# A change to a kernel

A Trainium2 kernel in raw Bass. Each change is traced through the code before it is run; then its result is given, and at the end why.

## The inputs

From the reference program:

~~~python
kernel_name = 'mk_gps_d2_gnn_r16_9a1049'
~~~

The reference program's inputs, by name, type and shape:

~~~text
x: float32 [3125, 256]
src: int32 [100000]
dst: int32 [100000]
edge_attr_128: float32 [100000, 128]
edge_type_8: int32 [100000]
node_type_4: int32 [3125]
L0_gnn_Wn: float32 [256, 256]
L0_gnn_bn: float32 [256]
L0_gnn_We: float32 [256, 128]
L0_gnn_be: float32 [256]
L0_gnn_attn: float32 [1, 1, 256]
L0_mix_w_qkv: float32 [768, 256, 5]
L0_mix_bn_gamma: float32 [768]
L0_mix_bn_beta: float32 [768]
L0_mix_w_dw: float32 [768, 1, 5]
L0_mix_w_pw: float32 [768, 32, 1]
L0_mix_w_res: float32 [256, 512, 1]
L0_mix_b_res: float32 [256]
L0_ffn_gate_w: float32 [256, 16]
L0_ffn_gate_b: float32 [16]
L0_ffn_w1: float32 [16, 256, 512]
L0_ffn_b1: float32 [16, 512]
L0_ffn_w2: float32 [16, 512, 256]
L0_ffn_b2: float32 [16, 256]
L0_ffn_gamma: float32 [256]
L0_ffn_beta: float32 [256]
L1_gnn_k_linears: float32 [4, 256, 256]
L1_gnn_q_linears: float32 [4, 256, 256]
L1_gnn_v_linears: float32 [4, 256, 256]
L1_gnn_a_linears: float32 [4, 256, 256]
L1_gnn_relation_att: float32 [8, 4, 64, 64]
L1_gnn_relation_msg: float32 [8, 4, 64, 64]
L1_gnn_relation_pri: float32 [8, 4]
L1_gnn_skip: float32 [4]
L1_mix_w_norm1: float32 [256]
L1_mix_w_qkv: float32 [256, 768]
L1_mix_w_out: float32 [256, 256]
L1_mix_b_out: float32 [256]
L1_mix_w_norm2: float32 [256]
L1_ffn_Wg: float32 [256, 8]
L1_ffn_bg: float32 [8]
L1_ffn_W1: float32 [8, 256, 512]
L1_ffn_b1: float32 [8, 512]
L1_ffn_W2: float32 [8, 512, 256]
L1_ffn_b2: float32 [8, 256]
~~~

## The kernel

This version passes the check below. Parts that the changes do not touch are left out, as marked.

~~~python
from contextlib import ExitStack
import math
import numpy as np
import concourse.bass as bass
from concourse import mybir
F32 = mybir.dt.float32
I32 = mybir.dt.int32
U32 = mybir.dt.uint32
BF16 = mybir.dt.bfloat16
ALU = mybir.AluOpType
ACT = mybir.ActivationFunctionType
X_AX = mybir.AxisListType.X
N = 3125
P = 125
NT = 25
D = 256
E = 100000
C = 784
EP = 128 * C
QC = C // 4
NTI = EP // 512
# ... lines 22 to 27 stand in the diff
MX = float(np.float32(0.99999))
T0 = float(0.5 * math.log((1.0 + MX) / (1.0 - MX)))
BLK = [(500 * b, min(500, N - 500 * b)) for b in range(7)]
class Eng:
    def __init__(self, engine, sem):
        self.engine, self.sem, self.n, self.seen = engine, sem, 0, {}
    def wait(self, *tokens):
        for t in tokens:
            if t is None:
                continue
            if isinstance(t, list):
                self.wait(*t)
                continue
            s, v = t
            if self.seen.get(id(s), 0) < v:
                self.seen[id(s)] = v
                self.engine.wait_ge(s, v)
    def op(self, fn, *tokens):
        self.wait(*tokens)
        self.n += 1
        fn(self.engine).then_inc(self.sem, 1)
        return (self.sem, self.n)
    def chain(self, fns, *tokens):
        t = None
        for k, fn in enumerate(fns):
            t = self.op(fn, t) if k else self.op(fn, *tokens)
        return t
    def do(self, fn, *tokens):
        self.wait(*tokens)
        fn(self.engine)
    @property
    def now(self):
        return (self.sem, self.n)
class Chan:
    def __init__(self, sem):
        self.sem, self.n = sem, 0
    def dma(self, eng, out, in_, *tokens):
        eng.wait(*tokens)
        self.n += 16
        eng.engine.dma_start(out, in_).then_inc(self.sem, 16)
        return (self.sem, self.n)
    def dma125(self, eng, out, in_, *tokens):
        self.dma(eng, out[0:112], in_[0:112], *tokens)
        return self.dma(eng, out[112:P], in_[112:P])
    @property
    def now(self):
        return (self.sem, self.n)
class Ring:
    def __init__(self, bufs):
        self.bufs, self.free, self.k = bufs, [None] * len(bufs), 0
    def take(self):
        i = self.k % len(self.bufs)
        self.k += 1
        return i, self.bufs[i], self.free[i]
def build(nc, I, out):
    ctx = ExitStack()
    with ctx:
        nsem = [0]
        def sem():
            nsem[0] += 1
            return ctx.enter_context(nc.semaphore(f"s{nsem[0]}"))
        V, A, T, G, S = (Eng(e, sem()) for e in (nc.vector, nc.scalar, nc.tensor, nc.gpsimd, nc.sync))
        ENG = [V, A, T, G, S]
        chans = []
        def chan():
            chans.append(Chan(sem()))
            return chans[-1]
        def barrier():
            every = [e.now for e in ENG if e.n] + [c.now for c in chans if c.n]
            for e in ENG:
                e.wait(every)
        WIDE = 52800
        mem = ctx.enter_context(nc.sbuf_tensor("mem", [128, WIDE], F32))
        bank = [ctx.enter_context(nc.psum_tensor(f"bank{i}", [128, 512], F32)) for i in range(8)]
        class Arena:
            def __init__(self, at):
                self.at = at
            def get(self, *dims, parts=128, dt=None):
                n = int(np.prod(dims))
                v = mem[0:parts, self.at:self.at + n]
                self.at += n
                assert self.at <= WIDE, self.at
                if dt is not None:
                    v = v.bitcast(dt)
                if len(dims) == 2:
                    v = v.rearrange("p (a b) -> p a b", b=dims[1])
                if len(dims) == 3:
                    v = v.rearrange("p (a b c) -> p a b c", b=dims[1], c=dims[2])
                return v
        def dram(name, shape, dt=F32):
            return nc.dram_tensor(name, shape, dt).ap()
        hp_d = dram("hp_d", [N, RW])
        hs_d = dram("hs_d", [EP, RW])
        rec0_d = dram("rec0_d", [EP, 2])
        rec1_d = dram("rec1_d", [EP, 5])
# ... lines 123 to 129 stand in the diff
        def bc(ap, axis, n):
            v = ap.unsqueeze(axis)
            shape = list(v.shape)
            shape[axis] = n
            return v.to_broadcast(shape)
        def rowb(ap, off, n, parts=128):
            return bass.AP(ap.tensor, off, [[0, parts], [1, n]])
        top = Arena(0)
        ident = top.get(128)
        iota = top.get(128)
        blk = top.get(128)
        tri = top.get(128)
        hm4 = top.get(4)
        ones = top.get(128)
        JV = top.get(NS)
# ... lines 145 to 150 stand in the diff
        st = top.get(NT, 6, parts=P)
        rstd = top.get(NT, parts=P)
        BASE = top.at
# ... lines 154 to 160 stand in the diff
            ts = [V.op(lambda e, t=t: e.bn_stats(st[:, t, :], src[:, t, :]), *tokens) for t in range(NT)]
            for t in range(NT):
                tk = V.op(lambda e, t=t: e.bn_aggr(mv[:, t, :], st[:, t, :]), ts[t])
            tk = V.op(lambda e: e.tensor_scalar(rstd, mv[:, :, 1], eps, None, ALU.add), tk)
            tk = A.op(lambda e: e.activation(rstd, rstd, ACT.Sqrt), tk)
# ... lines 166 to 174 left out
        srcI = s2.get(C, dt=I32)
# ... lines 176 to 183 left out
        sm = [s2.get(NT, parts=P) for _ in range(5)]
        s2_own = Arena(s2.at)
        dstI = Pt.bitcast(I32)
# ... lines 187 to 201 left out
        XTb = [s1.get(2, P) for _ in range(3)]
# ... lines 203 to 210 left out
        tk = V.op(lambda e: e.tensor_copy(attnCB, bc(attnC, 2, 128)), c_1.now)
# ... lines 212 to 217 left out
        rx, rt, rp = Ring(XNb), Ring(XTb), Ring(HPb)
        tone = [V.op(lambda e, b=b: e.memset(b, 1.0)) for b in HPb][-1]
        rb = Ring(bank[0:3])
        rm = Ring(bank[3:6])
        c_hp = [chan() for _ in HPb]
        xns, xts = {}, {}
# ... lines 224 to 227 left out
        def turn(t):
            ix, xn, t1 = xns.pop(t)
            ib, b, fb = rb.take()
            T.wait(c_in.now, fb, t1)
            for k in range(2):
                tp = T.op(lambda e: e.transpose(b[:, k * P:(k + 1) * P], xn[:, 128 * k:128 * k + 128], ident[0:P, 0:P]))
            rx.free[ix] = tp
            it, xt, ft = rt.take()
            rb.free[ib] = t3 = A.op(lambda e: e.activation(xt, b[:, 0:2 * P].rearrange("p (k n) -> p k n", k=2), ACT.Copy),
                                    tp, ft)
            xts[t] = (it, xt, t3)
# ... lines 239 to 264 left out
        def pass1():
# ... lines 266 to 272 left out
            for k in range(QC):
                i, g, fg = rg.take()
                G.wait(fg)
                for c in range(4):
                    cg[i].n += 16
                    G.do(lambda e, g=g, c=c, k=k, s=cg[i].sem: e.indirect_dma_start(
                        out=g[:, c, :], out_offset=None, in_=hp_d,
                        in_offset=bass.IndirectOffsetOnAxis(ap=srcI[:, 4 * k + c:4 * k + c + 1], axis=0)).then_inc(s, 16))
# ... lines 281 to 287 left out
        def edge_logits():
# ... lines 289 to 306 left out
            for k in range(C // 8):
                if k + 1 < C // 8:
                    load(k + 1)
                i, b, tin = got.pop(k)
                t1 = V.op(lambda e: e.tensor_tensor(b, b, bc(wB[:, 0:128], 1, 8), ALU.mult), tin)
                re.free[i] = V.op(lambda e: e.tensor_reduce(tt[:, 8 * k:8 * k + 8], b, X_AX, ALU.add), t1)
                yield
        mown = Arena(own.at)
        def mixer0():
# ... lines 316 to 322 left out
            bmv = mown.get(6, 2)
            bsc = mown.get(6)
            bbi = mown.get(6)
            wcf = Wc.rearrange("p k o -> p (k o)")
# ... lines 327 to 337 stand in the diff
            junk = VF[0:P, 0, 0:D]
            H0b = [VF[0:P, q, 0:D] for q in range(1, 4)]
            nmr = sm[4]
# ... lines 341 to 346 left out
            tk = V.chain([
# ... lines 348 to 353 left out
            tk = A.op(lambda e: e.activation(r, r, ACT.Ln), tk)
            tk = V.chain([
# ... lines 356 to 395 left out
            T.wait(tHQ)
# ... lines 397 to 447 left out
            for b, (l0, n) in enumerate(BLK):
                tb = TT[:, :, l0:l0 + n]
                T.wait(fnorm)
# ... lines 451 to 456 left out
                T.wait(fnorm)
# ... lines 458 to 490 left out
                for m0 in range(0, n, P):
                    tile = (l0 + m0) // P
                    i, ps, f = rf.take()
                    T.wait(f, ta, tv, c_m.now)
# ... lines 495 to 540 left out
        def softmax(z, ex, dst, ar, heads, tok):
# ... lines 542 to 576 left out
            for h in range(heads):
                zh, eh = z(h), ex(h)
                t1 = V.op(lambda e, zh=zh: e.tensor_tensor_scan(fw, pf, zh, 0.0, ALU.add, ALU.max), t, tpb, tlast)
# ... lines 580 to 582 left out
                tp = T.op(lambda e: e.transpose(cat[0:1, 128:256], bw[:, 0:1], ident), t2)
# ... lines 584 to 595 left out
                tv = V.chain([
# ... lines 597 to 600 left out
                    lambda e: e.tensor_scalar(uu, dst, dst[:, C - 1:C], -BIG, ALU.not_equal, ALU.mult),
                    lambda e: e.scalar_tensor_tensor(fw, uu, cols[:, 1:2], fw, ALU.add, ALU.max),
                    lambda e, zh=zh: e.tensor_tensor(fw, zh, fw, ALU.subtract),
# ... lines 604 to 609 stand in the diff
        zz = s3.get(C)
        t = V.chain([
            lambda e: e.tensor_tensor(zz, Pt, tt, ALU.add),
# ... lines 613 to 620 left out
        cnt = s3.get(NT - 1)
        GJ = s3.get(NT - 1)
        GI = s3.get(NT - 1, dt=I32)
        jn = s3.get(NT - 1)
# ... lines 625 to 632 stand in the diff
        tm = T.op(lambda e: e.matmul(bank[2][:, 0:NT - 1], ones, cnt, start=True, stop=True), tk)
        tk = V.chain([
            lambda e: e.tensor_copy(GI, bank[2][:, 0:NT - 1]),
            lambda e: e.tensor_scalar(GI, GI, 9, None, ALU.arith_shift_right),
# ... lines 637 to 648 left out
            lambda e: e.tensor_scalar(gs, gs, float(NTI), None, ALU.add),
            lambda e: e.tensor_tensor(gs[:, 0:NS - 1], gs[:, 0:NS - 1], SAME[:, 1:NS], ALU.mult),
            lambda e: e.memset(gs[:, NS - 1:NS], 0.0),
            lambda e: e.tensor_tensor(gs, gs, TJ, ALU.add),
# ... lines 653 to 659 stand in the diff
            qbuf = [ar.get(4, nrec) for _ in range(nb)]
            mbuf = [ar.get(4, P) for _ in range(3)]
            dl = [ar.get(4) for _ in range(3)]
            rr, rq, rm, rdl = Ring(rbuf), Ring(qbuf), Ring(mbuf), Ring(dl)
# ... lines 664 to 670 left out
            def add(g):
                ps, w, tm, ip = pend.pop(g)
# ... lines 673 to 676 left out
            for g in range(NS):
                i, rb_, fr = rr.take()
                _, qb_, _ = rq.take()
                S.wait(fr)
                cr[i].n += 32
                def load(e, g=g, rb_=rb_, qb_=qb_, s=cr[i].sem):
# ... lines 683 to 685 left out
                    e.dma_start(qb_.rearrange("p i f -> p (i f)"),
                                q_v[bass.ds(t, 1), :, :].rearrange("a p c -> (a p) c")).then_inc(s, 16)
# ... lines 688 to 695 left out
                T.wait(tv, tin, fp)
# ... lines 697 to 707 left out
        s3 = Arena(BASE)
# ... lines 709 to 721 left out
        for m in range(NT):
            t1 = V.op(lambda e, m=m: e.tensor_scalar(acc0[:, m, 0:D], acc0[:, m, 0:D], den[:, m:m + 1], 0.0,
# ... lines 724 to 726 left out
        def experts(ar, NE, y, wall, b2, gw, gb, func, weighted):
            nsl = (2 * N + NE * 127) // 128
            acc = ar.get(NT, D, parts=P)
            wb_ = [ar.get(WROW) for _ in range(5)]
            xb = [ar.get(2, D) for _ in range(4)]
# ... lines 732 to 737 left out
            gwc = ar.get(2, NE)
            gbB = ar.get(NE)
            lg = ar.get(NT, NE, parts=P)
            gate = ar.get(NT, NE, parts=P)
# ... lines 742 to 750 stand in the diff
            wa = ar.get(NT, parts=P)
# ... lines 752 to 762 stand in the diff
            cs.dma(A, b2r[0:NE, :], b2)
            cs.dma(A, gwc, gw.rearrange("(k p) n -> p k n", p=128))
# ... lines 765 to 781 stand in the diff
            for t in range(NT):
                tk1 = V.op(lambda e, t=t: e.max(mx[:, t, :], lg[:, t, :]), tk)
            for t in range(NT):
                tk1 = V.op(lambda e, t=t: e.max_index(mi[:, t, :], mx[:, t, :], lg[:, t, :]), tk1)
            io = bc(iota[0:P, 0:NE], 1, NT)
            tc = V.chain([
                lambda e: e.tensor_copy(mf, mi),
                lambda e: e.tensor_tensor(oh1, io, bc(mf[:, :, 0], 2, NE), ALU.is_equal),
# ... lines 790 to 818 stand in the diff
                lambda e: e.tensor_reduce(sl[:, 1, :], cm, X_AX, ALU.add),
                lambda e: e.tensor_copy(slI, sl),
            ], ts)
            csc = chan()
            G.wait(tl)
            for t in range(NT):
                for k in range(2):
                    csc.n += 16
                    G.do(lambda e, t=t, k=k: e.indirect_dma_start(
                        out=xs_d, out_offset=bass.IndirectOffsetOnAxis(ap=slI[:, k, t:t + 1], axis=0),
                        in_=y[:, t, :], in_offset=None).then_inc(csc.sem, 16))
            tsc = csc.now
            tg = tl
            if weighted:
                tk = V.op(lambda e: e.tensor_tensor(wb, mx[:, :, 1], mx[:, :, 0], ALU.subtract), tl)
                tk = A.op(lambda e: e.activation(wb, wb, ACT.Exp), tk)
# ... lines 835 to 841 left out
            tg = V.op(lambda e: e.tensor_tensor(gate, oh1, oh2, ALU.add), tg)
# ... lines 843 to 863 left out
            S.wait(ts)
            xt, wt, got, done = {}, {}, {}, {}
            def fetch(s):
                i, w, f = rw.take()
                S.wait(f)
                reg = S.engine.value_load(esI[0:1, s:s + 1], min_val=0, max_val=NE - 1)
                wt[s] = (i, w, cw[i].dma(S, w, wall[bass.ds(reg, 1), :, :].rearrange("a p c -> (a p) c")))
            def rows(s):
                i, x_, f = rx.take()
                n = min(2, nsl - s)
                got[s] = got[s + 1] = (i, x_, cx[i].dma(S, x_[:, 0:n, :], xs_v[:, s:s + n, :], f, tsc))
            def turn(s):
                i, x_, tin = got.pop(s)
                ib, b, f = rbt.take()
                for k in range(2):
                    tp = T.op(lambda e: e.transpose(b[:, 128 * k:128 * k + 128], x_[:, s % 2, 128 * k:128 * k + 128], ident),
                              tin, f)
                rx.free[i] = tp
                it, x_T, ft = rxT.take()
                rbt.free[ib] = tv = V.op(lambda e: e.tensor_copy(x_T, b[:, 0:256].rearrange("p (k n) -> p k n", k=2)), tp, ft)
                xt[s] = (it, x_T, tv)
# ... lines 885 to 936 left out
            G.wait(ryb.free)
            for t in range(NT):
                i, g, f = rg.take()
                G.wait(f)
                for k in range(2):
                    cg[i].n += 16
                    G.do(lambda e: e.indirect_dma_start(
                        out=g[:, k, :], out_offset=None, in_=ys_d,
                        in_offset=bass.IndirectOffsetOnAxis(ap=slI[:, k, t:t + 1], axis=0)).then_inc(cg[i].sem, 16))
                tv = tacc
                for k, wk in ((0, wa), (1, wb)):
                    if weighted:
                        tv = V.op(lambda e: e.scalar_tensor_tensor(acc[:, t, :], g[:, k, :], wk[:, t:t + 1], acc[:, t, :],
                                                                   ALU.mult, ALU.add), cg[i].now, tv, tg)
                    else:
                        tv = V.op(lambda e: e.tensor_tensor(acc[:, t, :], acc[:, t, :], g[:, k, :], ALU.add), cg[i].now, tv)
# ... lines 953 to 955 left out
        Y = f0.get(NT, D, parts=P)
# ... lines 957 to 961 left out
        ty = ln_apply(Y, X, ln_stats(X, 1e-5))
        T.wait(ty)
# ... lines 964 to 967 left out
        for m in range(NT):
            t1 = V.op(lambda e, m=m: e.tensor_tensor(Y[:, m, :], Y[:, m, :], gam[0:P, :], ALU.mult), tl[m], c_f.now)
            t1 = V.op(lambda e, m=m: e.tensor_tensor(Y[:, m, :], Y[:, m, :], bet[0:P, :], ALU.add), t1)
        t1 = V.op(lambda e: e.tensor_tensor(X, X, Y, ALU.add), t1)
        barrier()
        g1 = Arena(BASE)
# ... lines 974 to 1002 stand in the diff
            lambda e: e.tensor_scalar(f1_, f1_, 32.0, None, ALU.mult),
# ... lines 1004 to 1018 stand in the diff
        c_l = chan()
        for m, name in enumerate(("k_lin", "q_lin", "v_lin")):
            for kc in range(2):
                c_l.dma(A, LW[m][:, kc, :].rearrange("p (t n) -> p t n", t=4),
# ... lines 1023 to 1025 left out
        for m, name in enumerate(("att", "msg")):
            for h in range(4):
                hc, i = h // 2, h % 2
                c_l.dma(A, RA[m][64 * i:64 * i + 64, hc, :].rearrange("p (r o) -> p r o", r=8)[:, :, 64 * i:64 * i + 64],
                        I[name][h], tz)
        tk = V.op(lambda e: e.tensor_scalar(priB, priB, 0.125, None, ALU.mult), c_l.now)
        for hc in range(2):
            tk = V.op(lambda e, hc=hc: e.tensor_tensor(
                RA[0][:, hc, :].rearrange("p (r i d) -> p r i d", r=8, i=2),
# ... lines 1035 to 1126 stand in the diff
        prod = [s6.get(1024)]
        red = [s6.get(16) for _ in range(2)]
        SCg = s6.get(NS, 16)
        JP = s6.get(NS)
# ... lines 1131 to 1134 left out
        def pass2():
            rk, rp, rr, ri, rd, rmt = Ring(kvb), Ring(prod), Ring(red), Ring(kib), Ring(drb), Ring(MTb)
            ci = [chan() for _ in kib]
            cg = [chan() for _ in kvb]
            cs = [chan() for _ in kvb]
# ... lines 1140 to 1149 left out
            inp, kvs, mts, scs = {}, {}, {}, {}
            tsc = None
            def load(g):
                i, ki, f1 = ri.take()
                i2, dr, f2 = rd.take()
                S.wait(f1, f2)
# ... lines 1156 to 1176 left out
            def score(g):
# ... lines 1178 to 1189 left out
                else:
                    ir, r, fr = rr.take()
# ... lines 1192 to 1201 left out
            for g in range(NS):
                if g >= 1:
                    expand(g - 1)
                im, M, fm = rmt.take()
# ... lines 1206 to 1209 left out
                    spread(g + 1)
                ii, ki, i2, dr, tin = inp.pop(g)
                i, kv, f = rk.take()
                G.wait(f, tin)
# ... lines 1214 to 1220 stand in the diff
                if g >= 2:
                    score(g - 2)
                if g >= 4:
# ... lines 1224 to 1233 left out
        def mixer1():
# ... lines 1235 to 1240 left out
            HM = XN
# ... lines 1242 to 1315 left out
            for t in range(NT):
# ... lines 1317 to 1370 left out
                t2 = V.op(lambda e: e.scalar_tensor_tensor(HM[:, t, :], HM[:, t, :], r, wn2[0:P, :], ALU.mult, ALU.mult),
# ... lines 1372 to 1378 left out
        SC = s7.get(C, 4)
        tsc = c_r.dma(S, SC, sc_d[0:EP, :].rearrange("(p c) h -> p c h", p=128))
# ... lines 1381 to 1389 left out
        def make1(M, dd, rb_, qb_, td, tin):
            i, w, f = rvw.take()
            t1 = V.op(lambda e: e.tensor_tensor(M, bc(iota[:, 0:P], 1, 4), bc(dd, 2, P), ALU.is_equal), td)
            t2 = A.op(lambda e: e.activation(w[:, :, D:RW], qb_[:, :, 1:5], ACT.Copy), tin, f)
            tv = G.op(lambda e: e.tensor_tensor(w[:, :, 0:D].rearrange("p i (h d) -> p i h d", h=4),
                                                rb_.rearrange("p i (h d) -> p i h d", h=4),
                                                bc(qb_[:, :, 1:5], 3, 64), ALU.mult), tin, f)
            rvw.free[i] = (T.sem, T.n + 4)
# ... lines 1398 to 1400 left out
        AL = s7.get(2, 1024)
# ... lines 1402 to 1404 left out
        c_a = chan()
# ... lines 1406 to 1409 left out
        ts = A.op(lambda e: e.activation(skB, skB, ACT.Sigmoid), c_a.now)
# ... lines 1411 to 1414 left out
            lambda e: e.reciprocal(den, den),
        ], last)
        rg, rt = Ring(ag), Ring(agT)
# ... lines 1418 to 1450 stand in the diff
        ty = ln_apply(Y, X, ln_stats(X, 1e-5))
        T.wait(ty)
        moe, tmoe = experts(f1, 8, Y, I["f1_w"], I["f1_b2"], I["f1_gw"], I["f1_gb"],
# ... lines 1454 to 1456 left out
        S.wait(c_o.dma125(S, out.rearrange("(t p) d -> p t d", p=P), X, t))
        barrier()
def kernel(**a):
# ... lines 1460 to 1473 left out
    perm = np.array([96 * (b % 8) + 32 * (b // 8) + i for b in range(24) for i in range(32)])
    p = np.arange(128)
    feeds = {
# ... lines 1477 to 1482 stand in the diff
        "c_hm4": (p[:, None] // 32 == np.arange(4)[None, :]).astype(np.float32),
        "c_steps": np.tile(np.arange(NS, dtype=np.float32), (128, 1)),
        "WnT": a["L0_gnn_Wn"].T, "bn": a["L0_gnn_bn"],
# ... lines 1486 to 1513 left out
~~~

## The check

Each version is built for the chip and then run in the instruction-level simulator with its race detector on. The run must end, and the outputs must be finite and agree with the reference within bounds. A version can fail by a data race, a semaphore race, a deadlock, NaN or inf, wrong values, a read of memory that it has not written, or a refusal by the build. The simulator fills memory that was never written with NaN and refuses most reads of bytes that still belong to an earlier tile.

## Change 1, to the kernel above

~~~diff
--- before.py
+++ after.py
@@ -22,6 +22,7 @@
 NS = NTI + NT - 1
 WROW = 2052
 MS = (2 * N + 16 * 127) // 128 * 128
+NTS = (N + 4 * 127) // 128
 RW = 260
 BIG = 1.0e30
 PADN = 4000
@@ -123,7 +124,9 @@
         kvi_d = dram("kvi_d", [EP, 1], I32)
         dst_d = dram("dst_d", [2, EP], BF16)
         sc_d = dram("sc_d", [EP + 512 * NT, 4])
-        kv_d = dram("kv_d", [8 * N, 2 * D])
+        kv_d = dram("kv_d", [8 * (N + 128 * NTS), 2 * D])
+        q3_d = dram("q3_d", [N + 128 * NTS, 3 * D], BF16)
+        rid_d = dram("rid_d", [128 * NTS, 1], I32)
         vs_d = dram("vs_d", [512 * NS, D])
         xs_d = dram("xs_d", [MS, D])
         ys_d = dram("ys_d", [MS, D])
@@ -145,6 +148,12 @@
         REG = top.get(3, NS, dt=I32)
         SAME = top.get(NS)
         pid = top.get(1)
+        mk = top.get(4, NT, parts=P)
+        nid = top.get(NT, parts=P, dt=I32)
+        tslI = top.get(NT, parts=P, dt=I32)
+        tsrI = top.get(NT, parts=P, dt=I32)
+        rid = top.get(NTS, dt=I32)
+        tauI = top.get(NTS, parts=P, dt=I32)
         XAT = top.at
         X = top.get(NT, D, parts=P)
         mv = top.get(NT, 2, parts=P)
@@ -154,7 +163,7 @@
         c_in = chan()
         c_x = chan()
         c_x.dma125(S, X, I["x"].rearrange("(t p) d -> p t d", p=P))
-        for ap, name in ((ident, "c_ident"), (iota, "c_iota"), (blk, "c_blk"), (tri, "c_tri"), (pid, "c_pid"), (hm4, "c_hm4")):
+        for ap, name in ((ident, "c_ident"), (iota, "c_iota"), (blk, "c_blk"), (tri, "c_tri"), (pid, "c_pid"), (nid, "c_nid"), (hm4, "c_hm4")):
             c_in.dma(S, ap, I[name])
         t_ones = V.op(lambda e: e.memset(ones, 1.0))
         def ln_stats(src, eps, *tokens):
@@ -327,11 +336,7 @@
             wres = wcf[:, 0:4 * D].rearrange("p (k n) -> p k n", k=4)
             brB = wcf[:, 4 * D:5 * D]
             wdwC = mown.get(6)
-            ss3 = mown.get(NT, parts=P)
-            ss4 = mown.get(NT, parts=P)
-            f3 = mown.get(NT, parts=P)
-            f4 = mown.get(NT, parts=P)
-            n4 = mown.get(NT, parts=P)
+            ss3, ss4, f3, f4, n4 = sm
             FX = X
             c_m = chan()
             c_m.dma(A, wdwC, I["w_dw"])
@@ -604,6 +609,36 @@
                 ], tm)
                 tlast = A.op(lambda e, eh=eh: e.activation(eh, fw, ACT.Exp), tv)
             return tlast
+        def slots(ar, hot, NE, nsl, groupI, tok):
+            keep = ar.get(NE, NT, parts=P)
+            cum = ar.get(NE, NT, parts=P)
+            slot = ar.get(NE, NT, parts=P)
+            cnt = ar.get(NE, parts=P)
+            cntI = ar.get(NE, parts=P, dt=I32)
+            t0 = ar.get(NE, parts=P)
+            cmp = ar.get(nsl, NE - 1, parts=P)
+            es = ar.get(nsl, parts=P)
+            T.op(lambda e: e.matmul(bank[3][0:P, 0:NT * NE], tri[0:P, 0:P], hot, start=True, stop=True), tok)
+            tm = T.op(lambda e: e.matmul(bank[4][0:P, 0:NT * NE], ones[0:P, 0:P], hot, start=True, stop=True))
+            pre = bank[3][0:P, 0:NT * NE].rearrange("p (e t) -> p e t", t=NT)
+            tot = bank[4][0:P, 0:NT * NE].rearrange("p (e t) -> p e t", t=NT)
+            flat = lambda v: v.rearrange("p e t -> p (e t)")
+            return slot, V.chain([
+                lambda e: e.memset(keep, 1.0),
+                lambda e: e.memset(keep[:, :, 0:1], 0.0),
+                lambda e: e.tensor_tensor_scan(flat(cum), flat(keep), bank[4][0:P, 0:NT * NE], 0.0, ALU.mult, ALU.add),
+                lambda e: e.tensor_scalar(cntI, cum[:, :, NT - 1], 127.0, None, ALU.add),
+                lambda e: e.tensor_scalar(cntI, cntI, 7, None, ALU.arith_shift_right),
+                lambda e: e.tensor_copy(cnt, cntI),
+                lambda e: e.tensor_tensor_scan(t0, ones[0:P, 0:NE], cnt, 0.0, ALU.mult, ALU.add),
+                lambda e: e.tensor_tensor(t0, t0, cnt, ALU.subtract),
+                lambda e: e.tensor_tensor(cmp, bc(t0[:, 1:NE], 1, nsl), bc(iota[0:P, 0:nsl], 2, NE - 1), ALU.is_le),
+                lambda e: e.tensor_reduce(es, cmp, X_AX, ALU.add),
+                lambda e: e.tensor_copy(groupI, es),
+                lambda e: e.tensor_tensor(slot, cum, tot, ALU.subtract),
+                lambda e: e.tensor_tensor(slot, slot, pre, ALU.add),
+                lambda e: e.scalar_tensor_tensor(slot, bc(t0, 2, NT), 128.0, slot, ALU.mult, ALU.add),
+            ], tm)
         s3 = Arena(BASE)
         rec0 = s3.get(C, 2)
         aa = s3.get(C)
@@ -625,8 +660,11 @@
         gs = s3.get(NS)
         cmp = s3.get(NS, NT - 1)
         TJ = s3.get(NS)
+        ntI = s3.get(NT, parts=P, dt=I32)
+        ntF = s3.get(NT, parts=P)
         c_g = chan()
         c_g.dma(S, gs, I["c_steps"])
+        c_g.dma(S, ntI, I["ntype"])
         for j in range(1, NT):
             tk = V.op(lambda e, j=j: e.tensor_scalar(aa, dstF, float(P * j), None, ALU.is_lt, ALU.add,
                                                      accum_out=cnt[:, j - 1:j]), tx, V.now)
@@ -653,7 +691,36 @@
             lambda e: e.tensor_copy(REG[:, 2, :], gs),
         ], tm, c_g.now)
         tstep = tk
+        sm_ = s3.get(4, NT, parts=P)
+        slF = s3.get(NT, parts=P)
+        spare = s3.get(NTS)
+        tk = V.op(lambda e: e.tensor_copy(ntF, ntI), c_g.now)
+        for a in range(4):
+            tk = V.op(lambda e: e.tensor_scalar(mk[:, a, :], ntF, float(a), None, ALU.is_equal), V.now)
+        slot, tk = slots(s3, mk, 4, NTS, tauI, tk)
+        V.chain([
+            lambda e: e.tensor_tensor(sm_, slot, mk, ALU.mult),
+            lambda e: e.tensor_reduce(slF, sm_.rearrange("p e t -> p t e"), X_AX, ALU.add),
+            lambda e: e.tensor_copy(tslI, slF),
+            lambda e: e.tensor_scalar(tsrI, tslI, 7, None, ALU.arith_shift_right),
+            lambda e: e.tensor_copy(ntF, tsrI),
+            lambda e: e.scalar_tensor_tensor(slF, ntF, -128.0, slF, ALU.mult, ALU.add),
+            lambda e: e.scalar_tensor_tensor(slF, slF, float(NTS), ntF, ALU.mult, ALU.add),
+            lambda e: e.tensor_copy(tsrI, slF),
+            lambda e: e.tensor_scalar(spare, ones[:, 0:NTS], pid, float(NTS), ALU.mult, ALU.mult),
+            lambda e: e.tensor_tensor(spare, spare, iota[:, 0:NTS], ALU.add),
+            lambda e: e.tensor_scalar(rid, spare, float(N), None, ALU.add),
+        ], tk)
         barrier()
+        c_rid, c_rids = chan(), chan()
+        rid_v = rid_d.rearrange("(p s) a -> p (s a)", p=128)
+        G.wait(c_rid.dma(A, rid_v, rid))
+        for t in range(NT):
+            c_rids.n += 16
+            G.do(lambda e: e.indirect_dma_start(
+                out=rid_d, out_offset=bass.IndirectOffsetOnAxis(ap=tsrI[:, t:t + 1], axis=0),
+                in_=nid[:, t:t + 1], in_offset=None).then_inc(c_rids.sem, 16))
+        c_rid.dma(A, rid, rid_v, c_rids.now)
         def steps(acc, rows, rec, width, nrec, make, ar, tz, by_step):
             nb = 4
             rbuf = [ar.get(4, width) for _ in range(nb)]
@@ -742,9 +809,6 @@
             oh1 = ar.get(NT, NE, parts=P)
             oh2 = ar.get(NT, NE, parts=P)
             cm = ar.get(NT, NE, parts=P)
-            keep = ar.get(NE, NT, parts=P)
-            cum = ar.get(NE, NT, parts=P)
-            slot = ar.get(NE, NT, parts=P)
             mx = ar.get(NT, 8, parts=P)
             mi = ar.get(NT, 8, parts=P, dt=U32)
             mf = ar.get(NT, 8, parts=P)
@@ -752,11 +816,6 @@
             wb = ar.get(NT, parts=P)
             sl = ar.get(2, NT, parts=P)
             slI = ar.get(2, NT, parts=P, dt=I32)
-            cnt = ar.get(NE, parts=P)
-            cntI = ar.get(NE, parts=P, dt=I32)
-            t0 = ar.get(NE, parts=P)
-            cmp = ar.get(nsl, NE - 1, parts=P)
-            es = ar.get(nsl, parts=P)
             esI = ar.get(nsl, parts=P, dt=I32)
             gT = ar.get(NT, P)
             cs = chan()
@@ -765,17 +824,24 @@
             cs.dma(A, gbB, rowb(gb, 0, NE))
             rt = Ring(bank[0:2])
             ry = Ring(yTb)
-            for t in range(NT):
+            yTs = {}
+            def turn_y(t):
                 i, b, f = rt.take()
                 for k in range(2):
-                    tp = T.op(lambda e, t=t, k=k, b=b: e.transpose(b[:, k * P:(k + 1) * P], y[:, t, 128 * k:128 * k + 128],
-                                                                  ident[0:P, 0:P]), f)
+                    tp = T.op(lambda e: e.transpose(b[:, k * P:(k + 1) * P], y[:, t, 128 * k:128 * k + 128],
+                                                    ident[0:P, 0:P]), f)
                 iy, yT, fy = ry.take()
-                rt.free[i] = ta = A.op(lambda e, yT=yT, b=b: e.activation(
+                rt.free[i] = ta = A.op(lambda e: e.activation(
                     yT, b[:, 0:2 * P].rearrange("p (k n) -> p k n", k=2), ACT.Copy), tp, fy)
+                yTs[t] = (iy, yT, ta)
+            turn_y(0)
+            for t in range(NT):
+                if t + 1 < NT:
+                    turn_y(t + 1)
+                iy, yT, ta = yTs.pop(t)
                 for k in range(2):
-                    tm = T.op(lambda e, t=t, k=k, yT=yT: e.matmul(bank[2][0:P, NE * t:NE * t + NE], yT[:, k, :],
-                                                                 gwc[:, k, :], start=k == 0, stop=k == 1), ta, cs.now)
+                    tm = T.op(lambda e: e.matmul(bank[2][0:P, NE * t:NE * t + NE], yT[:, k, :], gwc[:, k, :],
+                                                 start=k == 0, stop=k == 1), ta, cs.now)
                 ry.free[iy] = tm
             tk = V.op(lambda e: e.tensor_tensor(lg, bank[2][0:P, 0:NT * NE].rearrange("p (t n) -> p t n", n=NE),
                                                 bc(gbB[0:P, :], 1, NT), ALU.add), tm, cs.now)
@@ -790,29 +856,8 @@
                 lambda e: e.tensor_tensor(oh2, io, bc(mf[:, :, 1], 2, NE), ALU.is_equal),
                 lambda e: e.tensor_tensor(cm, oh1, oh2, ALU.add),
             ], tk1)
-            cme = cm.rearrange("p t e -> p e t")
-            T.op(lambda e: e.matmul(bank[3][0:P, 0:NT * NE], tri[0:P, 0:P], cme, start=True, stop=True), tc)
-            tm = T.op(lambda e: e.matmul(bank[4][0:P, 0:NT * NE], ones[0:P, 0:P], cme, start=True, stop=True))
-            pre = bank[3][0:P, 0:NT * NE].rearrange("p (e t) -> p e t", t=NT)
-            tot = bank[4][0:P, 0:NT * NE].rearrange("p (e t) -> p e t", t=NT)
-            flat = lambda v: v.rearrange("p e t -> p (e t)")
-            ts = V.chain([
-                lambda e: e.memset(keep, 1.0),
-                lambda e: e.memset(keep[:, :, 0:1], 0.0),
-                lambda e: e.tensor_tensor_scan(flat(cum), flat(keep), bank[4][0:P, 0:NT * NE], 0.0, ALU.mult, ALU.add),
-                lambda e: e.tensor_scalar(cntI, cum[:, :, NT - 1], 127.0, None, ALU.add),
-                lambda e: e.tensor_scalar(cntI, cntI, 7, None, ALU.arith_shift_right),
-                lambda e: e.tensor_copy(cnt, cntI),
-                lambda e: e.tensor_tensor_scan(t0, ones[0:P, 0:NE], cnt, 0.0, ALU.mult, ALU.add),
-                lambda e: e.tensor_tensor(t0, t0, cnt, ALU.subtract),
-                lambda e: e.tensor_tensor(cmp, bc(t0[:, 1:NE], 1, nsl), bc(iota[0:P, 0:nsl], 2, NE - 1), ALU.is_le),
-                lambda e: e.tensor_reduce(es, cmp, X_AX, ALU.add),
-                lambda e: e.tensor_copy(esI, es),
-            ], tm)
+            slot, ts = slots(ar, cm.rearrange("p t e -> p e t"), NE, nsl, esI, tc)
             tl = V.chain([
-                lambda e: e.tensor_tensor(slot, cum, tot, ALU.subtract),
-                lambda e: e.tensor_tensor(slot, slot, pre, ALU.add),
-                lambda e: e.scalar_tensor_tensor(slot, bc(t0, 2, NT), 128.0, slot, ALU.mult, ALU.add),
                 lambda e: e.tensor_tensor(cm, slot.rearrange("p e t -> p t e"), oh1, ALU.mult),
                 lambda e: e.tensor_reduce(sl[:, 0, :], cm, X_AX, ALU.add),
                 lambda e: e.tensor_tensor(cm, slot.rearrange("p e t -> p t e"), oh2, ALU.mult),
@@ -974,29 +1019,27 @@
         XN = g1.get(NT, D, parts=P)
         dstF = g1.get(C)
         Q3 = g1.get(NT * 3 * D // 2, parts=P, dt=BF16).rearrange("p (t s d) -> p t s d", s=3, d=D)
-        ntI = g1.get(NT, parts=P, dt=I32)
-        ntF = g1.get(NT, parts=P)
-        mk = g1.get(4, NT, parts=P)
         g1_own = g1.at
         s5 = Arena(g1.at)
         tyl = ln_apply(XN, X, ln_stats(X, 1e-5))
-        srcI = s5.get(C, dt=I32)
-        dstI = s5.get(C, dt=I32)
         etI = s5.get(C, dt=I32)
-        f1_, f2_ = s5.get(C), s5.get(C)
         kvI = etI
         dst2 = [s5.get(C // 2, dt=BF16) for _ in range(2)]
-        rest = [s5.get(D, parts=P) for _ in range(2)]
+        rest = [s5.get(D) for _ in range(2)]
+        KVo = [s5.get(8, 512) for _ in range(2)]
+        early = Arena(s5.at - 4096)
+        srcI = early.get(C, dt=I32)
+        dstI = early.get(C, dt=I32)
+        f1_, f2_ = early.get(C), early.get(C)
         c_5 = chan()
         c_5.dma(S, srcI, I["src"])
         c_5.dma(S, dstI, I["dst"])
         c_5.dma(S, etI, I["etype"])
-        c_5.dma(S, ntI, I["ntype"])
         V.chain([
             lambda e: e.tensor_copy(dstF, dstI),
             lambda e: e.tensor_copy(f1_, srcI),
             lambda e: e.tensor_copy(f2_, etI),
-            lambda e: e.scalar_tensor_tensor(f2_, f2_, float(N), f1_, ALU.mult, ALU.add),
+            lambda e: e.scalar_tensor_tensor(f2_, f1_, 8.0, f2_, ALU.mult, ALU.add),
             lambda e: e.tensor_copy(kvI, f2_),
             lambda e: e.tensor_scalar(dstI, dstI, 5, None, ALU.arith_shift_right),
             lambda e: e.tensor_copy(f1_, dstI),
@@ -1004,15 +1047,12 @@
             lambda e: e.tensor_copy(dst2[0], f1_),
             lambda e: e.tensor_tensor(f1_, dstF, f1_, ALU.subtract),
             lambda e: e.tensor_copy(dst2[1], f1_),
-            lambda e: e.tensor_copy(ntF, ntI),
         ], c_5.now)
         tmk = V.now
         c_i = chan()
         c_i.dma(S, kvi_d.rearrange("(p c) a -> p (c a)", p=128), kvI, tmk)
         for k in range(2):
             c_i.dma(S, dst_d[k].rearrange("(p c) -> p c", p=128), dst2[k], tmk)
-        for a in range(4):
-            tmk = V.op(lambda e, a=a: e.tensor_scalar(mk[:, a, :], ntF, float(a), None, ALU.is_equal), V.now)
         LW = [s5.get(2, 1024) for _ in range(3)]
         RA = [s5.get(2, 1024) for _ in range(2)]
         priB = s5.get(32)
@@ -1035,92 +1075,120 @@
                 RA[0][:, hc, :].rearrange("p (r i d) -> p r i d", r=8, i=2),
                 bc(priB.rearrange("p (r h i) -> p r h i", r=8, h=2)[:, :, hc, :], 3, 64), ALU.mult), tk)
         tra = tk
-        XTb = [s5.get(2, P) for _ in range(2)]
-        kqv = [[s5.get(D, parts=P) for _ in range(2)] for _ in range(3)]
-        KTb = [s5.get(4, P) for _ in range(2)]
-        KVo = [s5.get(8, 512, parts=P) for _ in range(2)]
-        rx, rk, ro = Ring(XTb), Ring(KTb), Ring(KVo)
-        rq = [Ring(b) for b in kqv]
-        rr = Ring(rest)
-        rb = Ring(bank[0:2])
-        rm = Ring(bank[2:5])
-        ro_ps = Ring(bank[5:8])
-        c_kv = [chan() for _ in range(2)]
-        kv_v = kv_d.rearrange("(r n) d -> n r d", r=8)
-        T.wait(tyl)
+        xb = [s5.get(2, D) for _ in range(3)]
+        XTb = [s5.get(2, 128) for _ in range(2)]
+        kvr = [s5.get(512) for _ in range(2)]
+        qo = [s5.get(3 * D // 2, dt=BF16).rearrange("p (s d) -> p s d", s=3) for _ in range(2)]
+        KTb = [s5.get(4, 128) for _ in range(2)]
+        csc = chan()
+        G.wait(tyl)
         for t in range(NT):
-            i, b, f = rb.take()
+            csc.n += 16
+            G.do(lambda e: e.indirect_dma_start(
+                out=xs_d, out_offset=bass.IndirectOffsetOnAxis(ap=tslI[:, t:t + 1], axis=0),
+                in_=XN[:, t, :], in_offset=None).then_inc(csc.sem, 16))
+        tsc = csc.now
+        rxb, rx, rkv, rqo, rk, ro, rr = Ring(xb), Ring(XTb), Ring(kvr), Ring(qo), Ring(KTb), Ring(KVo), Ring(rest)
+        ro_ps = Ring([b[:, :] for b in bank[4:8]])
+        cx = [chan() for _ in xb]
+        c_kv = [chan() for _ in KVo]
+        c_q = [chan() for _ in qo]
+        xs_v = xs_d[0:128 * NTS, :].rearrange("(s p) d -> p s d", p=128)
+        kv_v = kv_d.rearrange("(n r) d -> n (r d)", r=8)
+        LWv = [w.rearrange("p k (t n) -> p k t n", t=4) for w in LW]
+        got, xts, kvs, kts = {}, {}, {}, {}
+        ft = fkv = fq = fkt = None
+        def rows(s):
+            i, x_, f = rxb.take()
+            n = min(2, NTS - s)
+            got[s] = got[s + 1] = (i, x_, cx[i].dma(S, x_[:, 0:n, :], xs_v[:, s:s + n, :], f, tsc))
+        def turn(s):
+            nonlocal ft
+            i, x_, tin = got.pop(s)
             for k in range(2):
-                tp = T.op(lambda e, t=t, k=k, b=b: e.transpose(b[:, k * P:(k + 1) * P], XN[:, t, 128 * k:128 * k + 128],
-                                                              ident[0:P, 0:P]), f)
+                tp = T.op(lambda e: e.transpose(bank[0][:, 128 * k:128 * k + 128], x_[:, s % 2, 128 * k:128 * k + 128], ident),
+                          tin, ft)
+            rxb.free[i] = tp
             ix, xt, fx = rx.take()
-            ta = A.op(lambda e, b=b, xt=xt: e.activation(xt, b[:, 0:2 * P].rearrange("p (k n) -> p k n", k=2), ACT.Copy),
-                      tp, fx)
-            rb.free[i] = ta
-            tdone = []
-            outs = []
-            for m in range(3):
-                iq, o, fo = rq[m].take()
-                tv = None
-                for half in range(2):
-                    im, ps, fm = rm.take()
-                    for k in range(2):
-                        tm = T.op(lambda e, m=m, k=k, half=half, ps=ps, xt=xt: e.matmul(
-                            ps[0:P, :], xt[:, k, :], LW[m][:, k, 512 * half:512 * half + 512], start=k == 0, stop=k == 1),
-                            ta, fm, c_l.now)
-                    for a in range(2):
-                        ty = 2 * half + a
-                        if ty == 0:
-                            tv = V.op(lambda e, o=o, ps=ps, t=t: e.tensor_scalar(o, ps[0:P, 0:D], mk[:, 0, t:t + 1], None,
-                                                                                 ALU.mult), tm, fo, tmk)
-                        else:
-                            tv = V.op(lambda e, o=o, ps=ps, t=t, a=a, ty=ty: e.scalar_tensor_tensor(
-                                o, ps[0:P, D * a:D * a + D], mk[:, ty, t:t + 1], o, ALU.mult, ALU.add), tm, tv)
-                    rm.free[im] = tv
-                outs.append((iq, o))
-                tdone.append(tv)
+            ft = A.op(lambda e: e.activation(xt, bank[0][:, 0:256].rearrange("p (k n) -> p k n", k=2), ACT.Copy), tp, fx)
+            xts[s] = (ix, xt, ft)
+        def typed(s):
+            nonlocal fkv, fq
+            ix, xt, ta = xts.pop(s)
+            tau = T.engine.value_load(tauI[0:1, s:s + 1], min_val=0, max_val=3)
+            for m, ps, f in ((0, bank[1][:, 0:D], fkv), (2, bank[1][:, D:2 * D], fkv), (1, bank[2][:, 0:D], fq)):
+                for k in range(2):
+                    tm = T.op(lambda e: e.matmul(ps, xt[:, k, :], LWv[m][:, k, bass.ds(tau, 1), :].rearrange("p a n -> p (a n)"),
+                                                 start=k == 0, stop=k == 1), ta, f, c_l.now)
+                if m == 2:
+                    tkv = tm
             rx.free[ix] = tm
-            iq, o = outs[1]
+            ik, kv, fk = rkv.take()
+            fkv = V.op(lambda e: e.tensor_copy(kv, bank[1][:, :]), tkv, fk)
+            kvs[s] = (ik, kv, fkv)
+            iq, o, fo = rqo.take()
             ir, r_, fr = rr.take()
-            hi, mid, lo = (Q3[:, t, k, :] for k in range(3))
-            t1 = A.op(lambda e: e.activation(hi, o, ACT.Copy), tdone[1])
-            t1 = rq[1].free[iq] = V.op(lambda e: e.tensor_tensor(r_, o, hi, ALU.subtract), t1, fr)
-            t1 = A.op(lambda e: e.activation(mid, r_, ACT.Copy), t1)
-            rr.free[ir] = V.op(lambda e: e.tensor_tensor(lo, r_, mid, ALU.subtract), t1)
-            i, b, f = rb.take()
-            T.wait(f, tdone)
-            for m in (0, 2):
-                o = outs[m][1]
-                for k in range(2):
-                    c = m + k
-                    tp = T.op(lambda e, o=o, k=k, c=c, b=b: e.transpose(b[:, c * P:(c + 1) * P], o[:, 128 * k:128 * k + 128],
-                                                                       ident[0:P, 0:P]))
-            for m in (0, 2):
-                rq[m].free[outs[m][0]] = tp
-            ik, kt, fk = rk.take()
-            ta = A.op(lambda e, b=b, kt=kt: e.activation(kt, b[:, 0:4 * P].rearrange("p (k n) -> p k n", k=4), ACT.Copy),
-                      tp, fk)
-            rb.free[i] = ta
+            t1 = A.op(lambda e: e.activation(o[:, 0, :], bank[2][:, 0:D], ACT.Copy), tm, fo)
+            fq = t1 = V.op(lambda e: e.tensor_tensor(r_, bank[2][:, 0:D], o[:, 0, :], ALU.subtract), t1, fr)
+            t1 = A.op(lambda e: e.activation(o[:, 1, :], r_, ACT.Copy), t1)
+            t1 = rr.free[ir] = V.op(lambda e: e.tensor_tensor(o[:, 2, :], r_, o[:, 1, :], ALU.subtract), t1)
+            G.wait(t1)
+            c_q[iq].n += 16
+            G.do(lambda e: e.indirect_dma_start(
+                out=q3_d, out_offset=bass.IndirectOffsetOnAxis(ap=rid[:, s:s + 1], axis=0),
+                in_=o.rearrange("p s d -> p (s d)"), in_offset=None).then_inc(c_q[iq].sem, 16))
+            rqo.free[iq] = c_q[iq].now
+        def turn2(s):
+            nonlocal fkt
+            ik, kv, tkv = kvs.pop(s)
+            for c in range(4):
+                tp = T.op(lambda e: e.transpose(bank[3][:, 128 * c:128 * c + 128], kv[:, 128 * c:128 * c + 128], ident), tkv, fkt)
+            rkv.free[ik] = tp
+            it, kt, f = rk.take()
+            fkt = A.op(lambda e: e.activation(kt, bank[3][:, :].rearrange("p (k n) -> p k n", k=4), ACT.Copy), tp, f)
+            kts[s] = (it, kt, fkt)
+        def relate(s):
+            it, kt, ta = kts.pop(s)
             io, ko, fo = ro.take()
             tev = []
             for m in range(2):
                 for hc in range(2):
                     for half in range(2):
                         im, ps, fm = ro_ps.take()
-                        tm = T.op(lambda e, m=m, hc=hc, half=half, ps=ps, kt=kt: e.matmul(
-                            ps[0:P, :], kt[:, 2 * m + hc, :], RA[m][:, hc, 512 * half:512 * half + 512], start=True,
-                            stop=True), ta, fm, tra)
-                        eng = A if (m * 4 + hc * 2 + half) % 8 not in (1, 4, 6) else V
+                        tm = T.op(lambda e: e.matmul(ps, kt[:, 2 * m + hc, :], RA[m][:, hc, 512 * half:512 * half + 512],
+                                                     start=True, stop=True), ta, fm, tra)
                         dst_ = ko[:, 4 * half:4 * half + 4, 256 * m + 128 * hc:256 * m + 128 * hc + 128]
-                        src_ = ps[0:P, :].rearrange("p (r d) -> p r d", r=4)
-                        if eng is A:
-                            te = A.op(lambda e, dst_=dst_, src_=src_: e.activation(dst_, src_, ACT.Copy), tm, fo)
+                        src_ = ps.rearrange("p (r d) -> p r d", r=4)
+                        if half == 0:
+                            te = A.op(lambda e: e.activation(dst_, src_, ACT.Copy), tm, fo)
                         else:
-                            te = V.op(lambda e, dst_=dst_, src_=src_: e.tensor_copy(dst_, src_), tm, fo)
+                            te = V.op(lambda e: e.tensor_copy(dst_, src_), tm, fo)
                         ro_ps.free[im] = te
                         tev.append(te)
-            rk.free[ik] = tm
-            ro.free[io] = c_kv[io].dma125(S, kv_v[P * t:P * t + P], ko, tev)
+            rk.free[it] = tm
+            G.wait(tev)
+            c_kv[io].n += 16
+            G.do(lambda e: e.indirect_dma_start(
+                out=kv_v, out_offset=bass.IndirectOffsetOnAxis(ap=rid[:, s:s + 1], axis=0),
+                in_=ko.rearrange("p r d -> p (r d)"), in_offset=None).then_inc(c_kv[io].sem, 16))
+            ro.free[io] = c_kv[io].now
+        rows(0)
+        rows(2)
+        turn(0)
+        typed(0)
+        turn(1)
+        turn2(0)
+        for s in range(NTS):
+            if s % 2 == 0 and s + 4 < NTS:
+                rows(s + 4)
+            if s + 1 < NTS:
+                typed(s + 1)
+            relate(s)
+            if s + 2 < NTS:
+                turn(s + 2)
+            if s + 1 < NTS:
+                turn2(s + 1)
+        c_5.dma125(S, Q3, q3_d[0:N, :].rearrange("(t p) (s d) -> p t s d", p=P, s=3), rqo.free)
         barrier()
         s6 = Arena(g1_own)
         kvb = [s6.get(4, 512) for _ in range(4)]
@@ -1214,7 +1282,7 @@
                 for c in range(4):
                     cg[i].n += 16
                     G.do(lambda e: e.indirect_dma_start(
-                        out=kv[:, c, :], out_offset=None, in_=kv_d,
+                        out=kv[:, c, :], out_offset=None, in_=kv_d[0:8 * N, :],
                         in_offset=bass.IndirectOffsetOnAxis(ap=ki[:, c:c + 1], axis=0)).then_inc(cg[i].sem, 16))
                 ri.free[ii] = cg[i].now
                 kvs[g] = (i, kv, cg[i].now)
@@ -1418,33 +1486,40 @@
         rb = Ring(bank[4:6])
         rm = Ring(bank[0:4])
         T.wait(last)
-        for m in range(NT):
+        ats = {}
+        def pre(m):
             i, a_, f = rg.take()
-            t1 = V.op(lambda e, m=m, a_=a_: e.tensor_tensor(
+            t1 = V.op(lambda e: e.tensor_tensor(
                 a_.rearrange("p (h d) -> p h d", h=4), acc1[:, m, 0:D].rearrange("p (h d) -> p h d", h=4),
                 bc(den[:, m, :], 2, 64), ALU.mult), t, f)
             ib, b, fb = rb.take()
             for k in range(2):
-                tp = T.op(lambda e, k=k, b=b, a_=a_: e.transpose(b[:, k * P:(k + 1) * P], a_[:, 128 * k:128 * k + 128],
-                                                                ident[0:P, 0:P]), t1, fb)
+                tp = T.op(lambda e: e.transpose(b[:, k * P:(k + 1) * P], a_[:, 128 * k:128 * k + 128], ident[0:P, 0:P]),
+                          t1, fb)
             rg.free[i] = tp
             it, at, ft = rt.take()
-            ta = A.op(lambda e, b=b, at=at: e.activation(at, b[:, 0:2 * P].rearrange("p (k n) -> p k n", k=2), ACT.Copy),
-                      tp, ft)
+            ta = A.op(lambda e: e.activation(at, b[:, 0:2 * P].rearrange("p (k n) -> p k n", k=2), ACT.Copy), tp, ft)
             rb.free[ib] = ta
+            ats[m] = (it, at, ta)
+        def post(m):
+            it, at, ta = ats.pop(m)
             tv = None
             for half in range(2):
                 im, ps, fm = rm.take()
                 for k in range(2):
-                    tm = T.op(lambda e, k=k, half=half, ps=ps, at=at: e.matmul(
-                        ps[0:P, :], at[:, k, :], AL[:, k, 512 * half:512 * half + 512], start=k == 0, stop=k == 1),
-                        ta, fm, c_a.now)
+                    tm = T.op(lambda e: e.matmul(ps[0:P, :], at[:, k, :], AL[:, k, 512 * half:512 * half + 512],
+                                                 start=k == 0, stop=k == 1), ta, fm, c_a.now)
                 for a in range(2):
-                    tv = V.op(lambda e, m=m, ps=ps, a=a, half=half: e.scalar_tensor_tensor(
+                    tv = V.op(lambda e: e.scalar_tensor_tensor(
                         X[:, m, :], ps[0:P, D * a:D * a + D], mk[:, 2 * half + a, m:m + 1], X[:, m, :], ALU.mult, ALU.add),
                         tm, tsk, tv)
                 rm.free[im] = tv
             rt.free[it] = tm
+        pre(0)
+        for m in range(NT):
+            if m + 1 < NT:
+                pre(m + 1)
+            post(m)
         barrier()
         f1 = Arena(BASE)
         Y = f1.get(NT, D, parts=P)
@@ -1477,6 +1552,7 @@
         "x": a["x"], "src": edges(a["src"], 0), "dst": edges(a["dst"], PADN), "etype": edges(a["edge_type_8"], 0),
         "edge_attr": a["edge_attr_128"], "ntype": a["node_type_4"].reshape(NT, P).T,
         "c_ident": np.eye(128, dtype=np.float32),
+        "c_nid": np.arange(N, dtype=np.int32).reshape(NT, P).T,
         "c_pid": p[:, None].astype(np.float32), "c_tri": (p[:, None] < p[None, :]).astype(np.float32),
         "c_iota": np.tile(np.arange(128, dtype=np.float32), (128, 1)),
         "c_blk": (p[:, None] // 32 == p[None, :] // 32).astype(np.float32),
~~~

### Trace

1. The hunks in order.
- Constants: `NTS = (3125 + 508)//128 = 28`.
- DRAM: `kv_d` grows to 8·(3125+3584) rows. `q3_d` and `rid_d` are new.
- `top` gains `mk` 100, `nid`, `tslI`, `tsrI` 25 each, `rid`, `tauI` 28 each: 231 words. `c_in` also loads `nid`.
- mixer0: `ss3..n4` become the five `sm` tiles.
- `slots()` is factored out of `experts` (banks 3 and 4). The s3 phase computes `mk`, `tslI`, `tsrI`, `tauI`, `rid`.
- After the barrier, `rid_d` is written, scattered into and read back (`c_rid`, `c_rids`).
- `experts`: `turn_y` runs one tile ahead.
- g1/s5: new arena order, `early` over `KVo[1]`, edge index 8·src+etype.
- Projection: scatter to `xs_d`, a type-sorted loop over 28 tiles on banks 0–7, scatters to `q3_d` and `kv_d`.
- pass2 gathers from `kv_d[0:8 * N, :]`. The last attention loop is split into `pre` and `post`. The feed `c_nid` is added.

2. Slot arithmetic. `pre` counts hot rows in lower partitions (`c_tri` is p<p'), `cum - tot` counts earlier tiles, and 128·`t0` adds the group base. `mk` is already e-major, as `slots` wants. The padded tile total is at most floor(3633/128) = 28, so slots stay below 3584. `tauI[s]` counts bases `t0[1..3]` that are <= s, so it lies in 0..3 and matches `max_val=3`.

3. `rid`. For slot 128s+p, `tsrI` becomes p·28+s. `rid_v` is "(p s) a", so that address is `rid[p, s]`. Unhit entries hold N+p·28+s, at most 6708, the last row of the 6709 in `q3_d` and `kv_v`. Real nodes hit rows below 3125. Every destination row is unique within a DMA.

4. Is the round trip ordered? `G.wait(c_rid.dma(A, rid_v, rid))` waits 16, then 25 scatters bring `c_rids` to 400. The read-back waits `c_rids.now`, so it follows the first DMA through G. `c_rid` reaches 32 only after G's wait on 16. Users of `rid` come after `barrier()` before `g1`, which lists all `chans`. `nid` was loaded on `c_in`, covered by the barrier before the scatters.

5. Inputs of the s3 part: `ntI` rides on `c_g`; both waits on `c_g.now` see 32, both DMAs. The mask ops wait `V.now`, and the T matmuls wait the last of them. Earlier readers of banks 3 and 4 lie in omitted lines; the visible chain through `tx` and `tm` is serial.

6. Does `early` destroy live bytes? It starts at `s5.at - 4096`, exactly `KVo[1]`, and takes 4·784 = 3136 words. `LW` follows `s5.at`, so it is clear of it. `KVo[1]` is first written in `relate(1)` after a matmul that waited `tra`, a V token later than the chain reading `srcI`, `dstI`, `f1_`, `f2_`. `kvI` and `dst2`, read by the `c_i` DMAs, are outside it. Ordered.

7. Space. `top`: 864+660+220+1+231 = 1976, then X 6400, `mv` 50, `st` 150, `rstd` 25, giving BASE 8601. XN, dstF and Q3 add 16784: 25385. s5 adds 784+784+512+8192+6144+4096+32 = 20544, then 1536+512+1024+768+1024 = 4864. The end is 50793 of 52800 words, 8028 bytes spare.

8. `xs_d` input. Scatters wait `tyl`; `rows` waits `tsc` = 400. The removed `T.wait(tyl)` guarded T reads of XN, and T now reads only `xb`, guarded by `tin`. Are padding rows a NaN source? `experts` read padding rows of this same tensor through the same transpose earlier, and a padding row becomes a padding output row routed to rid >= N, which neither `kv_d[0:8 * N, :]` nor `q3_d[0:N, :]` reads.

9. Rings. `xb` (3, pairs): rows(0), rows(2), rows(4) fill 0, 1, 2. At s=2, rows(6) takes slot 0, whose free token is from turn(1). At s=4, rows(8) takes slot 1, freed by turn(3). The last is rows(26) at s=22. `XTb`: turn(s+2) reuses the slot freed by typed(s). `kvr`: typed(s+1) reuses what turn2(s-1) freed. `KTb`: turn2(s+1) reuses what relate(s-1) freed. Each free token exists before it is taken; no backward wait appears.

10. PSUM. Bank 0 waits `ft`. Bank 1 holds K in columns 0–255 and V in 256–511; the second `start` clears bits only after K's two matmuls are complete in order, so K data stays. The V copy waits `tkv`, the last bank-1 matmul in order (0, 2, 1). Bank 2 is read by A, then by V after `t1`; the next matmul waits `fq`. Bank 3 waits `fkt`. Banks 4–7 each wait their own evacuation `fm`. No two engines overlap on a bank.

11. Output buffers. `o` is rewritten only after `fo`, the count of its previous scatter. G waits the V token after `lo`, which transitively follows `hi` and `mid`. `ko` is scattered after all eight `tev`. The final Q3 load waits `rqo.free`, both channels' 14·16 = 224. Barrier precedes pass2.

12. Legality. `T.engine.value_load` picks the moving operand with `bass.ds(tau, 1)`; the offset moves within the partition by 256 words, and dim 0 is kept. q3 source and destination are both bf16. The old path's mask-sum gives the same rows as a type select.

13. `8*src + etype` matches `kv_v` "(n r) d" with `ko` laid out r-major, 512 per relation; the highest is 24999, inside 8N.

14. Prefetch changes. `pre(m+1)` before `post(m)` and `turn_y(t+1)` before tile t's matmul each need two buffers in `agT` and `yTb`; both sizes are in omitted lines. `mk` in `post` is now in `top`. `slots` in `experts` keeps the same ops; `ts` is merely later.

15. mixer0: `n4` and `nmr` are both `sm[4]`. `nmr` belongs to the first normalisation, and `T.wait(tHQ)` stands between it and the block loop; the deciding uses are omitted. No printed line shows a clash.

16. Weighing: the printed lines show no fault. The riskiest new access is the overlay of `early` on `KVo[1]`, closed by the `tra` wait in `relate`. The residual risk is the `sm` aliasing and hidden ring sizes. The forecast is that the version should pass.

Verdict before the run: it passes the check (chance of passing: 77 in 100).

### Result

The version passed the check.

## Why change 1 passed

A near version failed with a data race:

~~~text
RaceCondition: Single-core race (core 0)
WRITE(q3_d) without proper synchronization with prior op WRITE(q3_d) that updates s66 to 224, but this WRITE only waited on s66 >= 208. Both are SDMA packets (numbered per (queue, engine) ring, over the whole run, in the order their producers registered them): prior is packet #985 on SWDGE queue 0 (qPoolDynamic) engine 11; current is packet #987 on SWDGE queue 0 (qPoolDynamic) engine 11: same ring (engine 11), but no packet from #985 up to (not including) #987 carries DMB or WB, and a bit on the later packet itself orders nothing before it. Remedy: DMB or WB on the earlier packet (or one betwe [cut]
[cut]
~~~

From that version to this one:

~~~diff
--- before.py
+++ after.py
@@ -125,6 +125,6 @@
         dst_d = dram("dst_d", [2, EP], BF16)
         sc_d = dram("sc_d", [EP + 512 * NT, 4])
-        kv_d = dram("kv_d", [8 * (N + 128), 2 * D])
-        q3_d = dram("q3_d", [N + 128, 3 * D], BF16)
+        kv_d = dram("kv_d", [8 * (N + 128 * NTS), 2 * D])
+        q3_d = dram("q3_d", [N + 128 * NTS, 3 * D], BF16)
         rid_d = dram("rid_d", [128 * NTS, 1], I32)
         vs_d = dram("vs_d", [512 * NS, D])
@@ -694,4 +694,5 @@
         sm_ = s3.get(4, NT, parts=P)
         slF = s3.get(NT, parts=P)
+        spare = s3.get(NTS)
         tk = V.op(lambda e: e.tensor_copy(ntF, ntI), c_g.now)
         for a in range(4):
@@ -707,5 +708,7 @@
             lambda e: e.scalar_tensor_tensor(slF, slF, float(NTS), ntF, ALU.mult, ALU.add),
             lambda e: e.tensor_copy(tsrI, slF),
-            lambda e: e.tensor_scalar(rid, ones[:, 0:NTS], pid, float(N), ALU.mult, ALU.add),
+            lambda e: e.tensor_scalar(spare, ones[:, 0:NTS], pid, float(NTS), ALU.mult, ALU.mult),
+            lambda e: e.tensor_tensor(spare, spare, iota[:, 0:NTS], ALU.add),
+            lambda e: e.tensor_scalar(rid, spare, float(N), None, ALU.add),
         ], tk)
         barrier()
@@ -1280,5 +1283,5 @@
                     cg[i].n += 16
                     G.do(lambda e: e.indirect_dma_start(
-                        out=kv[:, c, :], out_offset=None, in_=kv_d,
+                        out=kv[:, c, :], out_offset=None, in_=kv_d[0:8 * N, :],
                         in_offset=bass.IndirectOffsetOnAxis(ap=ki[:, c:c + 1], axis=0)).then_inc(cg[i].sem, 16))
                 ri.free[ii] = cg[i].now
~~~

The place most likely to break is the padding rows of the type-sorted tiles. Every `typed(s)` scatters 128 rows into `q3_d`, and padding slots keep their initial row number in `rid`.

`qo` has two buffers. `rqo.take()` makes tile s wait only for the scatter of tile s-2, so the scatters of tiles s-1 and s can be in flight together. Nothing orders them, so their rows must differ.

This version makes them differ. `spare` is `pid` times `float(NTS)` plus `iota`, and `rid` adds `float(N)`: row 3125 + 28p + s, from 3125 to 6708, distinct for every (p, s). Real entries become distinct node ids below 3125. `q3_d` and `kv_d` are enlarged to match.

The near version had `tensor_scalar(rid, ones[:, 0:NTS], pid, float(N), ALU.mult, ALU.add)`, row N + p in every tile. Padding at the same partition in neighbouring tiles then wrote one row twice. The message reports this on `q3_d`: the prior write takes s66 to 224, the fourteenth scatter on that channel, while the later one had waited only for 208. The pair is likely tiles 26 and 27.

The message gives the rule: between two writes, the same ring without a barrier bit is no order. The Trainium skill's DMA page agrees that two DMAs through one engine are unordered.

On a chip. No chip run of this version is shown, and a pass in the simulator leaves that open.

The trace in hindsight. The forecast was right. Step 3 comes nearest: it derives `rid[p, s]` = N+p·28+s and the limit 6708. It then concludes only "Every destination row is unique within a DMA", which is true but not enough. The near version also met that condition and raced. Uniqueness across scatters in flight was never tested, and step 11 follows the reuse of `o`, the tokens before each scatter and the final load of Q3, but not one scatter against the next. Step 16 therefore named the `early` overlay as the riskiest access.

The space total 50793, the 224 per channel and the ring trips recount correctly.

Steps 8, 14 and 15 rested partly on left-out lines: the contents of the `xs_d` padding, the sizes of `agT` and `yTb`, and the uses of `sm[4]`. The pass settles those doubts for the simulator only.

To carry over. When successive indirect scatters into one DRAM tensor may be in flight together, check that their destination rows, padding rows included, are distinct across the scatters as well as within each, or that a semaphore wait separates them.
